# A change to a kernel

A Trainium2 kernel in raw Bass. Each change is traced through the code before it is run; then its result is given, and at the end why.

## The inputs

From the reference program:

~~~python
kernel_name = 'mk_xattn_seq_d4_seqx_r4_3f62eb'
~~~

The reference program's inputs, by name, type and shape:

~~~text
x: float32 [8, 512, 256]
ctx_768: float32 [8, 64, 192]
L0_xattn_Wq1: float32 [256, 1024]
L0_xattn_Wk1: float32 [256, 1024]
L0_xattn_Wv1: float32 [256, 1024]
L0_xattn_Wo1: float32 [1024, 256]
L0_xattn_bo1: float32 [256]
L0_xattn_Wq2: float32 [256, 1024]
L0_xattn_Wk2: float32 [192, 1024]
L0_xattn_Wv2: float32 [192, 1024]
L0_xattn_Wo2: float32 [1024, 256]
L0_xattn_bo2: float32 [256]
L0_xattn_Wp: float32 [256, 2048]
L0_xattn_bp: float32 [2048]
L0_xattn_W2: float32 [1024, 256]
L0_xattn_b2: float32 [256]
L0_xattn_g1: float32 [256]
L0_xattn_be1: float32 [256]
L0_xattn_g2: float32 [256]
L0_xattn_be2: float32 [256]
L0_xattn_g3: float32 [256]
L0_xattn_be3: float32 [256]
L1_xattn_pre_w1: float32 [192, 256]
L1_xattn_pre_w2: float32 [256, 256]
L1_xattn_norm_w: float32 [4, 256]
L1_xattn_in_proj_w: float32 [4, 1024, 256]
L1_xattn_conv_w: float32 [4, 512, 4]
L1_xattn_conv_b: float32 [4, 512]
L1_xattn_x_proj_w: float32 [4, 48, 512]
L1_xattn_dt_proj_w: float32 [4, 512, 16]
L1_xattn_dt_proj_b: float32 [4, 512]
L1_xattn_A_log: float32 [4, 512, 16]
L1_xattn_D_param: float32 [4, 512]
L1_xattn_out_proj_w: float32 [4, 256, 512]
L1_xattn_final_norm_w: float32 [256]
L2_xattn_ln1_w: float32 [256]
L2_xattn_ln1_b: float32 [256]
L2_xattn_ln2_w: float32 [192]
L2_xattn_ln2_b: float32 [192]
L2_xattn_ln3_w: float32 [256]
L2_xattn_ln3_b: float32 [256]
L2_xattn_Wq: float32 [256, 256]
L2_xattn_Wkv: float32 [192, 512]
L2_xattn_Wproj: float32 [256, 256]
L2_xattn_bproj: float32 [256]
L2_xattn_W1: float32 [256, 1024]
L2_xattn_b1: float32 [1024]
L2_xattn_W2: float32 [1024, 256]
L2_xattn_b2: float32 [256]
L3_xattn_Wq: float32 [256, 256]
L3_xattn_bq: float32 [256]
L3_xattn_Wk: float32 [256, 192]
L3_xattn_bk: float32 [256]
L3_xattn_Wv: float32 [256, 192]
L3_xattn_bv: float32 [256]
L3_xattn_Wd: float32 [256, 256]
L3_xattn_bd: float32 [256]
L3_xattn_g_q: float32 [256]
L3_xattn_be_q: float32 [256]
L3_xattn_g_kv: float32 [192]
L3_xattn_be_kv: float32 [192]
~~~

## The kernel

This version passes the check below. Parts that the changes do not touch are left out, as marked.

~~~python
from contextlib import ExitStack
import concourse.bass as bass
from concourse import mybir
F32 = mybir.dt.float32
ALU = mybir.AluOpType
ACT = mybir.ActivationFunctionType
AX = mybir.AxisListType
P = 128
B, T, D, DC = 8, 512, 256, 192
PRE, S1 = 64, 576
KD = D // P
M = 64
# ... lines 13 to 16 left out
LAYERS, DI, DS, DTR, TAPS = 4, 512, 16, 16, 4
# ... lines 18 to 34 left out
        self.before, self.n = 0, n
# ... lines 36 to 40 left out
        self.before, self.n = i * share + start, 0
class Core:
    def __init__(self, nc, ctx, dram):
        self.nc, self.ctx, self.dram, self.taken = nc, ctx, dram, []
        sb = lambda name, shape: ctx.enter_context(nc.sbuf_tensor(name, shape, F32))
        self.X = sb("X", [P, KD, B, S1])
        self.C = sb("C", [P, 2, B * M])
# ... lines 48 to 53 left out
        self.banks = ctx.enter_context(nc.psum_tensor("banks", [P, 8, 512], F32))
# ... lines 55 to 63 left out
    def sem(self, name):
        self.taken.append(self.nc.alloc_semaphore(name=name))
# ... lines 66 to 123 left out
        last = e.tensor_tensor(centred[0:r, k, :], ap, core.lane_v[0:r, 0:N], ALU.subtract)
# ... lines 125 to 129 left out
        last = e.scalar_tensor_tensor(out=out[0:r, k, :], in0=centred[0:r, k, :], scalar=core.v(g, k)[0:r, :],
                                      in1=std[0:r, :], op0=ALU.mult, op1=ALU.mult)
# ... lines 132 to 135 left out
        last = e.activation(squared[0:r, k, :], centred[0:r, k, :], ACT.Square)
    last.then_inc(nm.squared, 1)
def norm_root_act(e, core, nm, ln, S, n, std, N):
# ... lines 139 to 142 left out
    e.activation(std, lane, ACT.Exp, scale=-0.5).then_inc(ln.s_free, 1)
# ... lines 144 to 147 left out
        last = e.activation(out[0:r, k, :], out[0:r, k, :], ACT.Identity, bias=core.v(be, k)[0:r, :])
# ... lines 149 to 155 left out
    norm_scale_dve(e, core, nm, ln, S(), [r for r, _ in x], centred, std, out, g)
# ... lines 157 to 164 left out
UNITS = 2
LAG = 2
PAIRS = H0 // 2
def self_attention(core):
# ... lines 169 to 200 left out
    with core.nc.Block() as block:
        @block.sync
        def _(e):
# ... lines 204 to 210 left out
            e.dma_start(core.C[:, 0, :], d["ctxT"][0:P]).then_inc(core.loaded, 16)
            for r in (0, DC - P):
                e.dma_start(core.C[r:r + DC - P, 1, :], d["ctxT"][P:DC]).then_inc(core.loaded, 16)
            load_weights(e, core, 1, [(0, d["L0_xattn_Wq2"]), (2048, d["L0_xattn_Wk2"]), (4096, d["L0_xattn_Wv2"]),
                                      (6144, d["L0_xattn_Wo2"])])
            for at, n in ((2048, "Wk2"), (4096, "Wv2")):
                e.dma_start(core.weights[1][DC - P:2 * (DC - P), at + INNER:at + 2 * INNER], d[f"L0_xattn_{n}"][P:DC, :]).then_inc(core.w_loaded[1], 16)
# ... lines 218 to 328 left out
        def _(e):
# ... lines 330 to 338 left out
            def body(b, more):
                V.round(b, V_SHARE, V_BEGIN)
                for m in range(0, 8, 2):
                    e.wait_ge(ln.v_full, V(1))
                    e.tensor_scalar(q[:, m, :], core.lane_v, DH0 ** -0.5, None, ALU.mult).then_inc(ln.v_free, 1)
# ... lines 344 to 359 left out
                def reciprocal(h, u):
                    slot = 2 * (h % 2) + u
                    e.wait_ge(exp_done, b * (H0 * UNITS) + (h * UNITS + u + 1))
                    e.reciprocal(rsum[:, slot, :], sums[:, slot, :]).then_inc(rsum_ready, 1)
# ... lines 364 to 404 left out
        def _(e):
# ... lines 406 to 410 left out
            def take_key(m):
                e.wait_ge(ln.s_full, S(1))
                e.activation(k_[:, m, :], core.lane_s, ACT.Copy).then_inc(ln.s_free, 1)
                S.add()
            def take_mixed(p):
                e.wait_ge(ln.s_full, S(1))
                e.activation(q[:, p, :], core.lane_s, ACT.Copy).then_inc(ln.s_free, 1)
# ... lines 418 to 420 left out
            def body(b, more):
                S.round(b, S_SHARE, S_BEGIN)
                for m in range(1, 8, 2):
                    e.wait_ge(ln.s_full, S(1))
                    e.activation(q[:, m, :], core.lane_s, ACT.Copy, scale=DH0 ** -0.5).then_inc(ln.s_free, 1)
# ... lines 426 to 428 left out
                def take_turned(g, u):
                    t = 2 * (g % 2) + u
                    e.wait_ge(t_full, b * (4 * H0) + (4 * g + 2 * u + 2))
                    e.activation(probsT[:, 1, :, t * P:(t + 1) * P],
                                 core.banks[:, 5, :].rearrange("p (k q) -> p k q", k=4), ACT.Copy).then_inc(ts_free, 1)
                def exponential(h, u):
                    slot = 2 * (h % 2) + u
# ... lines 436 to 441 left out
                for h in range(H0 + LAG):
# ... lines 443 to 453 left out
                    if h in VALUES_AT:
                        for t in VALUES_AT[h]:
                            e.wait_ge(ln.s_full, S(1))
                            e.activation(v_[:, t, 512:1024], core.lane_s, ACT.Copy).then_inc(ln.s_free, 1)
# ... lines 458 to 463 left out
                    if more and g == VARIANCE_HEAD:
# ... lines 465 to 467 left out
                        e.activation(core.lane_s, core.lane_s, ACT.Exp, scale=-0.5).then_inc(nm.rstd, 1)
# ... lines 469 to 479 left out
        def _(e):
            for b in range(B):
                for n in range(H0 * UNITS):
                    slot = n % (2 * UNITS)
# ... lines 484 to 488 left out
def cross_attention_0(core):
# ... lines 490 to 523 left out
    banks = core.banks
# ... lines 525 to 534 left out
    S = in_turn([("var", 0)] + [(what, b + d) for b in range(B + 1) for what, d in (("var", 1), ("out1", -1)) if 0 <= b + d < B])
# ... lines 536 to 566 left out
    with core.nc.Block() as block:
# ... lines 568 to 596 left out
        def _(e):
            def scale(b):
                s_lane_read(e, ("var", b))
                own = normed[:, b % 2]
                e.tensor_tensor(own, own, std.unsqueeze(1).to_broadcast([P, KD, T]), ALU.mult).then_inc(nm.scaled, 1)
            scale(0)
            for n in range(TILES):
# ... lines 604 to 606 left out
                e.tensor_tensor(view, view, rowsum[:, t, :].unsqueeze(2).to_broadcast([P, heads, M]), ALU.mult).then_inc(p_ready, 1)
# ... lines 608 to 711 left out
        def _(e):
# ... lines 713 to 728 left out
            for i in range(FOLDED_K, MADE, 2):
                room(e, i)
                e.tensor_scalar(destination(i), source(i), width ** -0.5, None, ALU.mult).then_inc(copied[0], 1)
# ... lines 732 to 755 left out
        def _(e):
# ... lines 757 to 759 left out
            def root(b):
# ... lines 761 to 763 left out
                e.activation(std, lane_s, ACT.Exp, scale=-0.5).then_inc(ln.s_free, 1)
# ... lines 765 to 777 left out
            for i in range(1, FOLDED_K, 2):
                room(e, i)
                e.activation(destination(i), source(i), ACT.Copy).then_inc(copied[1], 1)
# ... lines 781 to 784 left out
            for i in range(FOLDED_K + 1, MADE, 2):
                room(e, i)
                e.activation(destination(i), source(i), ACT.Copy, scale=width ** -0.5).then_inc(copied[1], 1)
            for n in range(TILES + BEHIND_T):
                b, t = divmod(n, QT)
                if n < TILES:
                    e.wait_ge(shifted, n + 1)
                    e.activation(probs[:, t, :], probs[:, t, :], ACT.Exp).then_inc(exp_done, 1)
# ... lines 793 to 804 left out
def feed_forward(core, name, side, w1, w2, norm, b1, b2, gated, prefetch, beside=None, opening=None):
# ... lines 806 to 821 left out
    bank = lambda i: core.banks[:, 2 * groups[i][0] + nth(i) % 2, :]
    MEAN_AT, VARIANCE_AT = len(groups) // 4, len(groups) // 2
    before = lambda lane, i: sum(which == lane for which, _ in groups[:i])
# ... lines 825 to 828 left out
    with core.nc.Block() as block:
# ... lines 830 to 887 left out
        def _(e):
# ... lines 889 to 894 left out
            def body(b, more):
                V.round(b, V_SHARE, 1)
                S.round(b, S_SHARE, 1)
                for i, (which, m) in enumerate(groups):
# ... lines 899 to 906 left out
                    if gated:
                        e.wait_ge(ln.s_free, S())
                        e.scalar_tensor_tensor(out=hidden[:, m, :], in0=bank(i), scalar=core.v(b1, m), in1=gate[:, m % 2, :],
                                               op0=ALU.add, op1=ALU.mult).then_inc(ln.v_free, 1)
# ... lines 911 to 959 left out
class Prepend:
    def __init__(self, core, hidden):
        self.core, self.hidden = core, hidden
        self.hidden_full, self.gated = core.sem("pre_hidden_full"), core.sem("pre_gated")
        self.out_full, self.kept = core.sem("pre_out_full"), core.sem("pre_kept")
        self.w1, self.w2 = wview(core, 0, 6144, 2, D), wview(core, 0, 6656, 2, D)
    def project(self, e):
        core = self.core
        for m in range(KD):
            for k, r in enumerate(CROWS):
                mm = e.matmul(core.banks[:, m, :], self.w1[0:r, k, m * P:(m + 1) * P], core.C[0:r, k, :], start=(k == 0), stop=(k == 1))
            mm.then_inc(self.hidden_full, 1)
        e.wait_ge(self.gated, KD)
# ... lines 973 to 976 left out
        e.wait_ge(self.kept, KD)
    def gate(self, e):
        for m in range(KD):
            e.wait_ge(self.hidden_full, m + 1)
            e.activation(self.hidden[:, m, :], self.core.banks[:, m, :], ACT.Silu).then_inc(self.gated, 1)
    def keep(self, e):
        for m in range(KD):
            e.wait_ge(self.out_full, m + 1)
            e.tensor_copy(self.core.X[:, m, :, 0:PRE], self.core.banks[:, 2 + m, :].rearrange("p (b t) -> p b t", b=B)).then_inc(self.kept, 1)
def feed_forward_0(core):
    d = core.dram
    feed_forward(core, "ff0", 0, wview(core, 0, 0, 2, 2048), wview(core, 0, 4096, 8, D), ("g3", "be3"), "bp", "b2_0", True,
                 lambda e: load_mamba(e, core), lambda e: fold_taps(e, core), Prepend)
class Second:
    def __init__(self, core):
        name = "cross2"
        _, at = core.area(0, 4 * KD * T)
        self.context, at = core.area(at, 2, B * M)
        self.ctx_squared, at = core.area(at, 2, B * M)
        self.ctx_std, at = core.area(at, B * M)
        self.k_all, at = core.area(at, KD, B * M)
        self.v_all, at = core.area(at, B // 2, D)
        self.kblk, at = core.area(at, 2, KD, 8 * M)
# ... lines 1000 to 1024 left out
def bring_keys(e, two, b):
    for h in range(8):
        e.dma_start(two.kblk[HW2 * h:HW2 * h + HW2, b % 2, :, h * M:h * M + M],
                    two.k_all[HW2 * h:HW2 * h + HW2, :, b * M:(b + 1) * M]).then_inc(two.keys_in[b % 2], 16)
def bring_values(e, two, b):
    for h in range(2):
        own, f = slice(h * M, h * M + M), h * HW2
        e.dma_start(two.vblk[own, b % 2, :, f:f + HW2], two.v_heads[b % 2 * M:b % 2 * M + M, b // 2, :, f:f + HW2]) \
            .then_inc(two.values_in[b % 2], 16)
def cross_attention_2(core):
# ... lines 1035 to 1045 left out
    probs, at = core.area(at, QT, heads * M)
# ... lines 1047 to 1058 left out
    banks = core.banks
# ... lines 1060 to 1069 left out
    S = in_turn([("var", 0), ("query", 0)] + [
        (what, b + d) for b in range(B + 1) for what, d in (("var", 1), ("mix", -1), ("query", 1)) if 0 <= b + d < B and (what, b + d) != ("var", 0)] + [("out1", B - 1)])
# ... lines 1072 to 1083 left out
    with core.nc.Block() as block:
        @block.sync
        def _(e):
# ... lines 1087 to 1092 left out
            load_weights(e, core, 0, [(2048, core.dram["L2_xattn_W1"]), (4096, core.dram["L2_xattn_W2"])])
# ... lines 1094 to 1100 left out
        def _(e):
            def scale(b):
                s_lane_read(e, ("var", b))
                e.tensor_tensor(normed, centred[:, b % 2], std.unsqueeze(1).to_broadcast([P, KD, T]), ALU.mult).then_inc(nm.scaled, 1)
            scale(0)
            for n in range(TILES):
                b, t = divmod(n, QT)
                if b + 1 < B and t == 0:
                    scale(b + 1)
                view = groups(probs[:, t, :])
                e.wait_ge(rsum_ready, n + 1)
                e.tensor_tensor(view, view, rowsum[:, t, :].unsqueeze(2).to_broadcast([P, heads, M]), ALU.mult).then_inc(p_ready, 1)
# ... lines 1113 to 1202 left out
        def _(e):
# ... lines 1204 to 1216 left out
            for n in range(TILES + BEHIND_T):
                b, t = divmod(n, QT)
                if n < TILES:
# ... lines 1220 to 1224 left out
                    e.tensor_tensor(groups(probs[:, t, :]), groups(scores_of(n)), rowmax[:, t, :].unsqueeze(2).to_broadcast([P, heads, M]),
# ... lines 1226 to 1243 left out
        def _(e):
# ... lines 1245 to 1247 left out
            def root(b):
# ... lines 1249 to 1251 left out
                e.activation(std, lane_s, ACT.Exp, scale=-0.5).then_inc(ln.s_free, 1)
            def affine(b):
                e.wait_ge(nm.scaled, b + 1)
                for k in range(KD):
                    last = e.activation(normed[:, k, :], normed[:, k, :], ACT.Identity, scale=core.v("l1w", k), bias=core.v("l1b", k))
                last.then_inc(nm.ready, 1)
            def take_query(b):
                v_lane_full(e, ("query", b))
                e.activation(q[:, 0, :], lane_v, ACT.Copy, scale=width ** -0.5).then_inc(ln.v_free, 1)
                s_lane_full(e, ("query", b))
                e.activation(q[:, 1, :], lane_s, ACT.Copy, scale=width ** -0.5).then_inc(ln.s_free, 1)
            def take_mixed(b):
                v_lane_full(e, ("mix", b))
                e.activation(mixed[:, 0, :], lane_v, ACT.Copy).then_inc(ln.v_free, 1)
                s_lane_full(e, ("mix", b))
                e.activation(mixed[:, 1, :], lane_s, ACT.Copy).then_inc(ln.s_free, 1)
# ... lines 1268 to 1273 left out
            for n in range(TILES + BEHIND_T):
                b, t = divmod(n, QT)
                if n < TILES:
                    e.wait_ge(shifted, n + 1)
                    e.activation(probs[:, t, :], probs[:, t, :], ACT.Exp).then_inc(exp_done, 1)
# ... lines 1279 to 1284 left out
                if n >= BEHIND_T:
                    s = (n - BEHIND_T) % QT
                    e.wait_ge(t_full, n - BEHIND_T + 1)
                    e.activation(probsT[:, :, s * P:(s + 1) * P], banks[:, 4:6, :].rearrange("p a (c q) -> p (a c) q", c=4), ACT.Copy) \
# ... lines 1289 to 1297 left out
def load_second(e, core):
    d = core.dram
    kv = d["L2_xattn_Wkv"]
    load_weights(e, core, 0, [(512, kv[:, 0:D]), (1024, kv[:, D:2 * D]), (0, d["L2_xattn_Wq"]), (1536, d["L2_xattn_Wproj"])])
    core.second.w_count = core.w_count[0]
def load_last(e, core):
    d = core.dram
    load_weights(e, core, 1, [(0, d["L3_Wq"]), (512, d["L3_Wk"]), (1024, d["L3_Wv"]), (1536, d["L3_Wd"])])
def last_attention(core):
# ... lines 1307 to 1312 left out
    probs, at = core.area(at, 2, QT, 2 * M)
# ... lines 1314 to 1316 left out
    banks = core.banks
# ... lines 1318 to 1326 left out
    with core.nc.Block() as block:
# ... lines 1328 to 1341 left out
        def _(e):
# ... lines 1343 to 1350 left out
            def scores(p):
                if p >= 2:
                    e.wait_ge(added, 4 * (p - 1))
                for i in range(2):
                    b = 2 * p + i
                    e.wait_ge(centred_ready, b + 1)
                    for t in range(QT):
                        c = (2 * t + i) * M
                        for k in range(KD):
                            mm = e.matmul(banks[:, p % 2, c:c + M], centred[:, b % 4, k, t * P:(t + 1) * P],
                                          kqg[:, k, b * M:(b + 1) * M], start=(k == 0), stop=(k == KD - 1))
# ... lines 1362 to 1377 left out
            def mix(p):
                e.wait_ge(t_copied, p + 1)
                for i in range(4):
                    f, r = i // 2, M * (i % 2)
                    e.matmul(o_bank(p, i), vo[r:r + M, p, f * P:(f + 1) * P], probsT[r:r + M, :], start=True, stop=True).then_inc(o_full, 1)
# ... lines 1383 to 1391 left out
        def _(e):
# ... lines 1393 to 1398 left out
            def shift(p):
                groups = lambda a: a.rearrange("p (g m) -> p g m", m=M)
                spread = lambda a: a.unsqueeze(2).to_broadcast([P, 8, M])
# ... lines 1402 to 1406 left out
                e.tensor_tensor(groups(own), groups(banks[:, p % 2, :]), spread(rstd[:, p % 2, :]), ALU.mult).then_inc(soft, 1)
                e.wait_ge(soft, soft_at(p, "scaled"))
                e.tensor_tensor(probs[:, p % 2], probs[:, p % 2], offset[:, p, :].unsqueeze(1).to_broadcast([P, QT, 2 * M]), ALU.add) \
# ... lines 1410 to 1414 left out
            def normalise(p):
                own = probs[:, p % 2].rearrange("p t (g m) -> p (t g) m", m=M)
# ... lines 1417 to 1421 left out
                e.tensor_tensor(own, own, rowsum.unsqueeze(2).to_broadcast([P, 8, M]), ALU.mult).then_inc(soft, 1)
# ... lines 1423 to 1438 left out
        def _(e):
# ... lines 1440 to 1444 left out
            def root(p):
# ... lines 1446 to 1449 left out
                e.activation(rstd[:, p % 2, :], lane, ACT.Exp, scale=-0.5).then_inc(rooted, 1)
# ... lines 1451 to 1454 left out
            for p in range(pairs):
                own = probs[:, p % 2]
                e.wait_ge(soft, soft_at(p, "shifted"))
                e.activation(own, own, ACT.Exp).then_inc(exp_done, 1)
# ... lines 1459 to 1465 left out
                e.activation(probsT, banks[:, 3, :], ACT.Copy).then_inc(t_copied, 1)
TC = 512
CHUNKS = B * S1 // TC
STEPS = LAYERS * CHUNKS
BODIES = 2 * CHUNKS
UN = 64
PAIRS_N = UN // 2
GROUPS = DI // 64
SP_ = DS // 2
BY_POOL = ((0, 5), (0, 3, 6), (0, 4), (0, 2, 4))
NQ = sum(len(a) for a in BY_POOL)
ND = PAIRS_N - NQ
RING, BEHIND = 6, 3
# ... lines 1479 to 1493 left out
def vec_from(core, layer, first, last):
    return layer_of(core.dram["layer_vec"], layer)[:, LW[first][0]:LW[last][0] + LW[last][1]]
# ... lines 1496 to 1501 left out
def load_raw(e, core, layer):
    rows = core.dram["conv_rows"][layer]
    e.dma_start(fold_part(core, layer, TAPS - 1), core.dram["in_w"][layer].rearrange("(k p) n -> p k n", p=P)[:, :, 0:DI]) \
# ... lines 1505 to 1508 left out
def fold_taps(e, core):
    for layer in range(LAYERS):
        raw, taps = fold_part(core, layer, TAPS - 1), [fold_part(core, layer, j) for j in range(TAPS - 1)]
        e.wait_ge(core.taps_raw[layer % 2], RAW_LOAD * (layer // 2 + 1))
        for tap in taps:
            e.tensor_tensor(tap[:, 1, :], raw[:, 1, :], tap[:, 0, :], ALU.mult).then_inc(core.taps_folded, 1)
        e.wait_ge(core.taps_folded, layer * 7 + 3)
        for tap in taps:
            e.tensor_tensor(tap[:, 0, :], raw[:, 0, :], tap[:, 0, :], ALU.mult).then_inc(core.taps_folded, 1)
        e.wait_ge(core.taps_folded, layer * 7 + 6)
        e.tensor_tensor(raw, raw, fold_row(core, layer).unsqueeze(1).to_broadcast([P, KD, DI]), ALU.mult).then_inc(core.taps_folded, 1)
# ... lines 1520 to 1526 left out
def load_z(e, core, layer):
    e.dma_start(part(core, ZW_AT, KD, DI), tiled(core.dram["in_w"], layer)[:, :, DI:]).then_inc(core.z_loaded, 16)
def load_middle(e, core, layer):
    e.dma_start(part(core, XW_AT, KI, 48), tiled(core.dram["x_w"], layer)).then_inc(core.middle_loaded, 16)
    e.dma_start(core.weights[1][0:DTR, DTW_AT:DTW_AT + DI], layer_of(core.dram["dt_w"], layer)).then_inc(core.middle_loaded, 16)
    e.dma_start(layer_vec(core, "dt_b", "A_log"), vec_from(core, layer, "dt_b", "A_log")).then_inc(core.middle_loaded, 16)
def load_out(e, core, layer):
    e.dma_start(part(core, OUT_AT, KI, D), tiled(core.dram["out_w"], layer)).then_inc(core.out_loaded, 16)
# ... lines 1535 to 1537 left out
    core.first_loaded, core.middle_loaded = core.sem("first_loaded"), core.sem("middle_loaded")
    core.out_loaded, core.z_loaded = core.sem("out_loaded"), core.sem("z_loaded")
    core.taps_raw = [core.sem("taps_raw0"), core.sem("taps_raw1")]
    core.taps_folded, core.taps_stored = core.sem("taps_folded"), core.sem("taps_stored")
    core.taps = core.nc.dram_tensor("mamba_taps", (LAYERS, P, TAPS * KD * DI), F32, kind="Internal").ap()
# ... lines 1543 to 1554 left out
def val(N, per, off):
    l, j = N
    return l * (BODIES * per) + (j * per + off)
def table(*names):
    return {name: i for i, name in enumerate(names)}
LANE_V = table("E3", "C", "H1", "H2", "F0", "E1")
LANE_S = table("B0", "G", "H0", "H3", "E0", "E2")
LANE_Y = table("B1", "F2", "F1", "F3")
BEFORE_V, BEFORE_S = table("C", "E1"), table("E0", "E2")
V_BASE, S_BASE = len(BEFORE_V) + len(LANE_V), len(BEFORE_S) + len(LANE_S)
def v_at(N, name):
    return BEFORE_V[name] + 1 if N[1] == -2 else val(N, len(LANE_V), V_BASE + LANE_V[name] + 1)
def s_at(N, name):
    return BEFORE_S[name] + 1 if N[1] == -2 else val(N, len(LANE_S), S_BASE + LANE_S[name] + 1)
def v_before(N, name):
# ... lines 1570 to 1575 stand in the diff
    dt_rep, at = core.area(at, 2, 2, TC)
    u_rep, at = core.area(at, 2, 2, TC)
    x, at = core.area(at, 2, KI, TC)
    z, at = core.area(at, 2, KI, TC)
    dt, at = core.area(at, KI, TC)
    u, at = core.area(at, KI, TC)
    normed, at = core.area(at, 2, KD, TC + TAPS - 1)
    xdbl, at = core.area(at, TC)
    state, at = core.area(at, UN)
    decay, at = core.area(at, UN)
# ... lines 1586 to 1590 left out
    bc = core.weights[0][:, 0:SP_ * 2 * TC].rearrange("p (a c t) -> p a c t", a=SP_, c=2)
# ... lines 1592 to 1597 left out
    banks = core.banks
# ... lines 1599 to 1602 left out
    chunk = lambda c: X[:, :, (c % CHUNKS) * TC:(c % CHUNKS + 1) * TC]
    scratch = core.nc.dram_tensor("mamba_bc", (2, 2, DS, TC), F32, kind="Internal").ap()
    ln = Lanes(core, "mamba")
    S = lambda name: core.sem(f"mamba_{name}")
    set_up, cleared = S("set_up"), S("cleared")
    decay_exp, decay_ready, decay_set = S("decay_exp"), S("decay_ready"), S("decay_set")
    diag_ready = S("diag_ready")
    squared_ready, rstd, silu = S("squared"), S("rstd"), S("silu")
    bc_stored = S("bc_stored")
    bc_ready = [S(f"bc_ready{a}") for a in range(SP_ // 2)]
# ... lines 1613 to 1629 stand in the diff
    y_at = lambda N, name: val(N, len(LANE_Y), len(LANE_Y) + LANE_Y[name] + 1)
    y_free_at = lambda N, name: val(N, KI - 1, {"F3": 3, "F2": 4, "F1": 5}[name])
    early_at = lambda N, d=0: val(N, 1, 3 + d)
    u_done_at = lambda N, pair, d: val(N, KI, KI + 2 * pair + d)
    rep_at = lambda N, k: val(N, 256, 128 * (k // 2 + 1))
    previous = lambda N: (N[0], N[1] - 1)
    following = lambda N: (N[0], N[1] + 1)
    ring_pair = lambda n, j: ring[:, (n * PAIRS_N + j) % RING]
# ... lines 1638 to 1641 left out
    def project_x(e, m, half, c, lane, nb, full):
        p = reset_of(c)
        for j in ((3, 2), (1, 0))[half]:
            d = TAPS - 1 - j
            for a, b in ([(0, TC)] if p is None or d == 0 else [(0, p), (p + d, TC)] if p else [(d, TC)]):
                for k in range(KD):
                    mm = e.matmul(lane[:, a:b], conv_w[j][:, k, m * P:(m + 1) * P], nb[:, k, a + j:b + j],
                                  start=(d == 0 and k == 0), stop=(j == 0 and b == TC and k == KD - 1))
# ... lines 1650 to 1663 left out
    def mean_pe(e, N, nb):
        e.wait_ge(ln.v_free, v_before(N, "C"))
# ... lines 1666 to 1669 left out
    def late_pe(e, N, j, c, xi, nb, gone):
# ... lines 1671 to 1675 left out
        if j == PE_B[1]:
            if N[1] >= 0:
                e.wait_ge(gated, gated_at(previous(N), KI - 1))
# ... lines 1679 to 1694 left out
        if j == G_AT[0]:
            e.wait_ge(ln.s_free, s_before(N, "G"))
            e.wait_ge(silu, val(N, 2, 4))
# ... lines 1698 to 1705 left out
        if j == PE_F[2]:
            if N[1] >= 0:
                e.wait_ge(gated, gated_at(N, 0))
            project_z(e, N, 2, ybank[0], nb).then_inc(y_full, 1)
        if j == PE_F[1]:
            if N[1] >= 0:
                e.wait_ge(gated, gated_at(N, 1))
# ... lines 1713 to 1718 left out
        if j == PE_F[3]:
            if N[1] >= 0:
                e.wait_ge(gated, gated_at(N, 2))
# ... lines 1722 to 1724 left out
    def early_pe(e, N, j, c, nb):
        if j == PE_C:
            mean_pe(e, N, nb)
        if j == E_AT[0][0]:
            e.wait_ge(ln.s_free, s_before(N, "E0"))
            e.wait_ge(ln.v_free, v_at(N, "C"))
# ... lines 1731 to 1753 left out
    def soft_plus(e, N, pair):
        if N[1] >= 0:
            for s in range(2):
                e.wait_ge(rep_in[s], rep_at(N, 2 * pair))
        ts, tv = ((0, 1), (3, 2))[pair]
        e.wait_ge(ln.s_full, s_at(N, f"H{ts}"))
# ... lines 1760 to 1775 stand in the diff
        xc = chunk(c + CHUNKS - 1)[:, m, :] if N[1] >= 0 else scrap[:, 18 + 2 * m:20 + 2 * m]
        if m == 0:
            e.wait_ge(ln.s_full, s_at(N, "B0"))
            e.activation(xc, lane_s if N[1] >= 0 else lane_s[:, 0:2], ACT.Copy).then_inc(ln.s_free, 1)
        else:
            e.wait_ge(y_full, y_at(N, "B1"))
            e.activation(xc, ybank[1] if N[1] >= 0 else ybank[1][:, 0:2], ACT.Copy).then_inc(y_added, 1)
    def late_act(e, N, n, i, c, xi, zi, zn):
        if i == F_OUT[3] and N[1] >= 0:
            e.wait_ge(y_full, y_at(previous(N), "F3"))
            e.activation(zn[:, 3, :], ybank[0], ACT.Copy).then_inc(y_free, 1)
        if i == E_OUT[1]:
            e.wait_ge(ln.v_full, v_at(previous(N), "E1"))
            e.activation(xi[:, 1, :], lane_v, ACT.Identity, bias=lv("conv_b", 1)).then_inc(ln.v_free, 1)
        if i == E_OUT[2]:
            e.wait_ge(ln.s_full, s_at(previous(N), "E2"))
# ... lines 1792 to 1795 left out
        if i == SILU_AT[1]:
            if N[1] >= 0:
                e.wait_ge(y_free, y_free_at(N, "F3"))
                e.wait_ge(ln.v_free, v_at(previous(N), "F0"))
# ... lines 1800 to 1803 left out
        if i == SILU_AT[0]:
            e.wait_ge(ln.v_free, v_at(N, "E3"))
            e.wait_ge(ln.s_free, s_at(previous(N), "E2"))
# ... lines 1807 to 1811 left out
        if i == G_OUT:
            e.wait_ge(ln.s_full, s_at(N, "G"))
            if N[1] >= 0:
                e.wait_ge(bc_stored, val(N, 16, 16))
            e.activation(xdbl[0:48, :], lane_s[0:48, :], ACT.Copy).then_inc(ln.s_free, 1)
# ... lines 1817 to 1821 left out
        if i == F_OUT[2]:
            e.wait_ge(y_full, y_at(N, "F2"))
            e.activation(zi[:, 2, :], ybank[0], ACT.Copy).then_inc(y_free, 1)
        if i == F_OUT[1]:
            e.wait_ge(y_full, y_at(N, "F1"))
            e.activation(zi[:, 1, :], ybank[1], ACT.Copy).then_inc(y_free, 1)
        if i == F_OUT[0]:
            e.wait_ge(ln.v_full, v_at(N, "F0"))
            e.activation(zi[:, 0, :], lane_v, ACT.Copy).then_inc(ln.v_free, 1)
    SQUARE_AT, RSTD_AT, SCALE_AT = 5, (21, 23), 26
    def early_act(e, N, i, c, xe, nb, nb_before):
        if i == SQUARE_AT:
            if N[1] != -2:
                e.activation(nb[:, :, 0:TAPS - 1], nb_before[:, :, TC:], ACT.Copy)
            e.activation(nb[:, :, TAPS - 1:], chunk(c + 2), ACT.Square).then_inc(squared_ready, 1)
        if i == RSTD_AT[0]:
            e.wait_ge(ln.v_full, v_at(N, "C"))
            e.activation(lane_v, lane_v, ACT.Ln, bias=core.eps[:]).then_inc(rstd, 1)
        if i == RSTD_AT[1]:
            e.wait_ge(rstd, val(N, 2, 5))
            e.activation(lane_v, lane_v, ACT.Exp, scale=-0.5).then_inc(rstd, 1)
# ... lines 1843 to 1845 left out
    def early_dve(e, N, i, c, nb):
        if i == SCALE_AT:
            e.wait_ge(rstd, val(N, 2, 6))
        if i in (SCALE_AT, SCALE_AT + 1):
            k = i - SCALE_AT
            last = e.scalar_tensor_tensor(out=nb[:, k, TAPS - 1:], in0=chunk(c + 2)[:, k, :], scalar=lv("norm", k), in1=lane_v,
                                          op0=ALU.mult, op1=ALU.mult)
            if k == 1:
                last.then_inc(ln.v_free, 1)
    def gate(e, N, k, zi):
        e.wait_ge(summed, summed_at(N, SP_ * (k + 1) - 1))
        if k == 0:
            e.wait_ge(silu, val(N, 2, 3))
# ... lines 1859 to 1865 stand in the diff
        e.activation(decay_next, layer_vec(core, "A_log", "A_log"), ACT.Exp).then_inc(decay_exp, 1)
    def bound_decay(e):
        e.tensor_tensor(decay_next, decay_next, tiny.to_broadcast([P, UN]), ALU.add).then_inc(decay_ready, 1)
    def times_x(e, N, pair, xi, c):
        e.wait_ge(ln.s_free, s_at(N, ("H0", "H3")[pair]))
        e.wait_ge(ln.v_free, v_at(N, ("H1", "H2")[pair]))
        at = slice(2 * pair, 2 * pair + 2)
        e.tensor_tensor(u[:, at, :], dt[:, at, :], xi[:, at, :], ALU.mult).then_inc(u_done, 1)
        e.wait_ge(u_done, u_done_at(N, pair, 1))
        p = reset_of(c)
        e.tensor_tensor(scrap[:, 12:14] if p is None else dt[:, at, p], far, core.one[:, 0:2], ALU.mult).then_inc(u_done, 1)
    def build_diag(e):
        e.tensor_tensor(diag, core.ident[:].unsqueeze(1).to_broadcast([P, KI, P]),
                        layer_vec(core, "D", "D").unsqueeze(2).to_broadcast([P, KI, P]), ALU.mult).then_inc(diag_ready, 1)
    def spread_dt(e, k):
        s = k % 2
        for h in range(2):
            for q in range(2):
                e.dma_start(dt_rep[64 * q:64 * q + 64, s, h, :], dt[64 * h:64 * h + 64, k, :]).then_inc(rep_in[s], 16)
    def spread_u(e, k):
        s = k % 2
        for h in range(2):
            for q in range(2):
                e.dma_start(u_rep[64 * q:64 * q + 64, s, h, :], u[64 * h:64 * h + 64, k, :]).then_inc(rep_in[s], 16)
    def store_bc(e, N, b):
        e.wait_ge(ln.s_free, s_at(N, "G"))
# ... lines 1892 to 1897 stand in the diff
            store_bc(e, (0, -1), 0)
            e.wait_ge(bc_stored, 16)
            for a in range(2):
                for q in range(2):
                    load_bc(e, (0, -1), a, q, 0)
            e.wait_ge(u_done, u_done_at((0, -1), 0, 2))
            spread_dt(e, 0)
            spread_u(e, 0)
            for a in range(2, SP_):
# ... lines 1907 to 1909 left out
            for l in range(LAYERS // 2):
                for j in range(BODIES):
                    N, c = (l, j), j % CHUNKS
                    layer = l * 2 + j // CHUNKS
                    after = (l * 2 + 2) % LAYERS if j >= CHUNKS else l * 2 + 1
# ... lines 1915 to 1920 stand in the diff
                    spread_dt(e, 2)
                    spread_u(e, 2)
                    if c == CHUNKS - 2:
                        load_first(e, core, after)
                    store_bc(e, N, (j + 1) % 2)
                    e.wait_ge(scanned, scanned_at(N, 31))
                    spread_dt(e, 3)
                    e.wait_ge(bc_stored, val(N, 16, 32))
# ... lines 1929 to 1933 left out
                    e.wait_ge(scanned, scanned_at(N, 47))
# ... lines 1935 to 1937 left out
                    for a in range(SP_):
                        pair = 3 * SP_ + a
                        if by_pool(pair):
                            e.wait_ge(prod_q, prod_q_at(N, pair))
                        else:
                            e.wait_ge(prod_d, prod_d_at(N, pair))
                        load_bc(e, N, a, 0, (j + 1) % 2)
                        load_bc(e, N, a, 1, (j + 1) % 2)
            for a in range(SP_ // 2):
# ... lines 1947 to 1952 stand in the diff
            e.wait_ge(core.out_loaded, OUT_LOAD * (LAYERS + 1))
        @block.tensor
        def _(e):
            e.wait_ge(set_up, SET_UP)
            e.wait_ge(core.first_loaded, FIRST_LOAD)
            for j in range(PAIRS_N):
# ... lines 1959 to 1962 left out
            for j in range(PAIRS_N):
# ... lines 1964 to 1967 left out
            for l in range(LAYERS // 2):
                for n in range(BODIES):
                    N, c = (l, n), n % CHUNKS
                    layer = l * 2 + n // CHUNKS
                    for j in range(PAIRS_N):
                        k, a = j // SP_, j % SP_
# ... lines 1974 to 1987 left out
                        if by_pool(j):
# ... lines 1989 to 1991 left out
                        for h in range(2):
                            mm = e.matmul(ybank[k % 2][64 * h:64 * h + 64, :], fold, ring_pair(n, j)[:, h, :], start=False, stop=(a == SP_ - 1))
                        mm.then_inc(summed, 1)
            N = (LAYERS // 2, 0)
            e.wait_ge(gated, gated_at(previous(N), KI - 1))
# ... lines 1997 to 2001 left out
        def _(e):
            e.memset(state, 0.0).then_inc(set_up, 1)
# ... lines 2004 to 2009 left out
            e.memset(scrap[:, 3:4], 0.0).then_inc(gated, 1)
# ... lines 2011 to 2017 left out
            for l in range(LAYERS // 2):
                for n in range(BODIES):
                    N, c = (l, n), n % CHUNKS
                    layer = l * 2 + n // CHUNKS
                    for i in range(UN):
                        j, h = i // 2, i % 2
                        k, a = j // SP_, j % SP_
# ... lines 2025 to 2027 left out
                        for f in range(KI - 1):
                            if i == 16 * (f + 1) + 7:
                                gate(e, N, f, z[:, n % 2])
                        if i == 7:
                            gate(e, previous(N), KI - 1, z[:, (n + 1) % 2])
# ... lines 2033 to 2039 stand in the diff
                            times_c(e, N, n, j - 1, 1)
                        if h == 1 and not by_pool(j):
                            e.wait_ge(scanned, scanned_at(N, i - 1))
                            times_c(e, N, n, j, 0)
                        if h == 1 and j == PAIRS_N - 1 and not by_pool(j):
                            e.wait_ge(scanned, scanned_at(N, i))
                            times_c(e, N, n, j, 1)
            N = (LAYERS // 2, 0)
            gate(e, previous(N), KI - 1, z[:, (BODIES - 1) % 2])
            for m in range(KD):
                e.wait_ge((ln.s_full, ln.v_full)[m], (s_at(previous(N), "E2"), v_at(previous(N), "E1"))[m] + 1)
# ... lines 2051 to 2053 left out
        def _(e):
# ... lines 2055 to 2063 left out
            for l in range(LAYERS // 2):
                for n in range(BODIES):
                    N, c = (l, n), n % CHUNKS
                    layer = l * 2 + n // CHUNKS
                    if c == 0:
                        e.wait_ge(da_full, da_full_at(previous(N), UN - 1))
                        e.wait_ge(decay_ready, layer + 1)
                        e.activation(decay, decay_next, ACT.Copy, scale=-1.0).then_inc(decay_set, 1)
                        e.wait_ge(decay_set, layer + 1)
                    for i in range(UN):
                        j, h = i // 2, i % 2
                        k, a = j // SP_, j % SP_
# ... lines 2076 to 2084 stand in the diff
                            e.wait_ge(core.first_loaded, layer * FIRST_LOAD + 2 * FIRST_LOAD)
                        late_act(e, N, n, i, c, x[:, (n + 1) % 2], z[:, (n + 1) % 2], z[:, n % 2])
                        early_act(e, N, i, c, x[:, n % 2], normed[:, n % 2], normed[:, (n + 1) % 2])
                        if c == CHUNKS - 1 and i == 41:
                            next_decay_act(e)
        @block.gpsimd
        def _(e):
# ... lines 2092 to 2100 left out
            for l in range(LAYERS // 2):
                for n in range(BODIES):
                    N, c = (l, n), n % CHUNKS
                    layer = l * 2 + n // CHUNKS
                    for j in range(PAIRS_N):
                        k, a = j // SP_, j % SP_
                        if k == 0:
                            e.wait_ge(bc_ready[a // 2], val(N, 64, 64))
                        if a == 0:
                            e.wait_ge(rep_in[k % 2], rep_at(N, k))
                        e.wait_ge(summed, val(N, PAIRS_N, j + 1))
                        e.tensor_tensor(ring_pair(n, j), u_rep[:, k % 2], bc[:, a, 0, :].unsqueeze(1).to_broadcast([P, 2, TC]), ALU.mult) \
                            .then_inc(fed, 1)
                        q = j - BEHIND
                        if q >= 0 and by_pool(q):
                            e.wait_ge(kept, prod_q_at(N, q))
                            e.tensor_tensor(ring_pair(n, q), ring_pair(n, q), bc[:, q % SP_, 1, :].unsqueeze(1).to_broadcast([P, 2, TC]), ALU.mult) \
# ... lines 2118 to 2127 left out
def final_norm(core):
    two, last = Second(core), Third(core)
    core.second, core.third = two, last
# ... lines 2131 to 2135 left out
    banks = core.banks
    with core.nc.Block() as block:
# ... lines 2138 to 2146 left out
        def _(e):
# ... lines 2148 to 2154 left out
            for k, r in CTX_ROWS:
                mm = e.matmul(banks[:, 0, :], core.mean_c[0:r, :], core.C[0:r, k, :], start=(k == 0), stop=(k == 1))
# ... lines 2157 to 2223 left out
        def _(e):
            def root(b):
# ... lines 2226 to 2230 left out
                e.activation(lane(b), lane(b), ACT.Exp, scale=-0.5).then_inc(rooted, 1)
# ... lines 2232 to 2243 left out
            e.activation(two.ctx_std, banks[:, 1, :], ACT.Exp, scale=-0.5).then_inc(two.ctx_act, 1)
# ... lines 2245 to 2255 left out
            e.activation(two.k_all[:, 1, :], banks[:, 3, :], ACT.Copy).then_inc(two.copied[1], 1)
# ... lines 2257 to 2261 left out
            e.activation(two.v_all[:, 2:4, :], banks[:, 5, :].rearrange("p (a n) -> p a n", a=2), ACT.Copy).then_inc(two.copied[1], 1)
            root(6)
            e.wait_ge(last.made, MADE["v1"])
            e.activation(last.vT[:, 1, :], banks[:, 3, :], ACT.Copy).then_inc(last.act, 1)
            root(7)
            for m in range(KD):
                e.wait_ge(last.made, MADE["q0"] + m)
                e.activation(last.kq[:, m, :], banks[:, m, :], ACT.Copy).then_inc(last.act, 1)
            e.wait_ge(last.made, MADE["o1"])
            e.activation(last.vo[:, 2:4, :], banks[:, 5, :].rearrange("p (a n) -> p a n", a=2), ACT.Copy).then_inc(last.act, 1)
        @block.vector
        def _(e):
            def scale(b):
                e.wait_ge(rooted, b + 1)
                for k in range(KD):
                    x = core.X[:, k, b, PRE:S1]
                    done = e.scalar_tensor_tensor(out=x, in0=x, scalar=core.v("final", k), in1=lane(b), op0=ALU.mult, op1=ALU.mult)
                done.then_inc(scaled, 1)
            e.wait_ge(two.ctx_full, 1)
            for k, r in CTX_ROWS:
                done = e.tensor_tensor(two.context[0:r, k, :], core.C[0:r, k, :], banks[0:r, 0, :], ALU.subtract)
            done.then_inc(two.ctx_dve, 1)
            ones = core.one[:, 0:1].to_broadcast([P, P])
            for k in range(KD):
                e.tensor_scalar(last.beq_rep[:, k, :], ones, core.v("beq", k), None, ALU.mult)
                e.tensor_scalar(last.bq_rep[:, k, :], ones, core.v("bq", k), None, ALU.mult)
            scale(0)
            scale(1)
            e.wait_ge(two.ctx_act, 3)
            e.wait_ge(two.ctx_dve, 1)
            for to, gain, ready in ((last.context, "gkv", last.dve), (two.context, "l2w", two.ctx_dve)):
                for k, r in CTX_ROWS:
                    done = e.scalar_tensor_tensor(out=to[0:r, k, :], in0=two.context[0:r, k, :], scalar=core.v(gain, k)[0:r, :],
                                                  in1=two.ctx_std[0:r, :], op0=ALU.mult, op1=ALU.mult)
                done.then_inc(ready, 1)
            scale(2)
            scale(3)
            e.wait_ge(two.kv_full, 1)
            e.tensor_copy(two.k_all[:, 0, :], banks[:, 2, :]).then_inc(two.copied[0], 1)
            scale(4)
# ... lines 2302 to 2305 left out
            scale(5)
            e.wait_ge(last.made, MADE["v0"])
            e.tensor_copy(last.vT[:, 0, :], banks[:, 2, :]).then_inc(last.dve, 1)
            scale(6)
            scale(7)
            for m in range(KD):
                e.wait_ge(last.act, MADE_ACT["q0"] + m)
                e.tensor_scalar(last.kqg[:, m, :], last.kq[:, m, :], core.v("gq", m), None, ALU.mult).then_inc(last.dve, 1)
# ... lines 2314 to 2321 left out
def start(core):
    d = core.dram
    c_ready = core.const_ready
    with core.nc.Block() as block:
# ... lines 2326 to 2331 left out
        def _(e):
            e.memset(core.mean_d[:], 1.0 / D).then_inc(c_ready, 1)
            e.memset(core.mean_c[:], 1.0 / DC).then_inc(c_ready, 1)
# ... lines 2335 to 2342 left out
def build(nc, dram, out):
    with ExitStack() as ctx:
        core = Core(nc, ctx, dram)
        core.out = out
        start(core)
        for stage in STAGES:
            first = len(core.taken)
            stage(core)
            if stage is mamba:
                core.release(first)
def layouts(i):
    import numpy as np
    cols = lambda a, w=P: np.asarray(a).reshape(-1, w).T
    def tall(a):
        return np.concatenate([np.asarray(a), np.zeros(2 * P - DC, np.float32)]).reshape(2, P).T
# ... lines 2358 to 2360 left out
    layer_parts = {
        "norm": per_layer(g("L1_xattn_norm_w")[..., None]), "conv_b": per_layer(g("L1_xattn_conv_b")[..., None]),
        "dt_b": per_layer(g("L1_xattn_dt_proj_b")[..., None]),
        "D": per_layer(g("L1_xattn_D_param")[..., None]), "A_log": g("L1_xattn_A_log").reshape(LAYERS, GROUPS, 64, SP_, 2).transpose(0, 4, 2, 1, 3).reshape(LAYERS, P, -1),
# ... lines 2365 to 2377 left out
    a = {
        "xT": g("x").transpose(2, 0, 1), "ctxT": g("ctx_768").transpose(2, 0, 1).reshape(DC, B * M),
# ... lines 2380 to 2391 left out
def kernel(**inputs):
# ... lines 2393 to 2396 left out
    dram = {n: nc.dram_tensor(f"in_{n}", a.shape, F32, kind="ExternalInput").ap() for n, a in arrays.items()}
    out = nc.dram_tensor("out_T", (D, B, T), F32, kind="ExternalOutput").ap()
    build(nc, dram, out)
    r = run_bass_kernel_spmd(nc, [{f"in_{n}": a for n, a in arrays.items()}], core_ids=[0])
    return r.results[0]["out_T"].transpose(1, 2, 0)
~~~

## The check

Each version is built for the chip and then run in the instruction-level simulator with its race detector on. The run must end, and the outputs must be finite and agree with the reference within bounds. A version can fail by a data race, a semaphore race, a deadlock, NaN or inf, wrong values, a read of memory that it has not written, or a refusal by the build. The simulator fills memory that was never written with NaN and refuses most reads of bytes that still belong to an earlier tile. The race detector takes semaphore waits and drains, with what follows from them, as order. Queue order serves between TensorE's matmuls and transposes, except in the row-tile case below; on another engine it does not order a compute instruction's write after an earlier compute instruction's read, whatever the distance. It also counts as data races, when nothing orders them, two engines on one PSUM bank and 32-partition quadrant, reads included; two matmuls from different row tiles of one tiling mode into one bank and quadrant; and two Pool instructions in which different Q7 cores both read or both write the same 16 partitions, the cores being counted from each operand's start partition. A wait on an engine's compute instruction covers its earlier compute instructions. Most reads of SBUF or PSUM bytes last written under another tensor's name are refused, padding included.

## Change 1, to the kernel above

~~~diff
--- before.py
+++ after.py
@@ -1570,6 +1570,15 @@
     return BEFORE_V[name] if N[1] == -2 else val(N, len(LANE_V), V_BASE + LANE_V[name])
 def s_before(N, name):
     return BEFORE_S[name] if N[1] == -2 else val(N, len(LANE_S), S_BASE + LANE_S[name])
+def decay_slots():
+    slot, earlier, last = [], [], [None, None, None]
+    for g in range(STEPS * PAIRS_N):
+        slots = range(3) if g < (STEPS - 1) * PAIRS_N else range(2)
+        s = min(slots, key=lambda t: -1 if last[t] is None else last[t])
+        slot.append(s)
+        earlier.append(last[s])
+        last[s] = g
+    return slot, earlier
 def mamba(core):
     at = 0
     ring, at = core.area(at, RING, 2, TC)
@@ -1613,17 +1622,22 @@
     u_done, kept, saved = S("u_done"), S("kept"), S("saved")
     rep_in = [S("rep_in0"), S("rep_in1")]
     da_full, fed, scanned, prod_d, prod_q, summed = S("da_full"), S("fed"), S("scanned"), S("prod_d"), S("prod_q"), S("summed")
-    gated = S("gated")
+    gated, context_back = S("gated"), S("context_back")
     y_full, y_free, y_added = S("y_full"), S("y_free"), S("y_added")
     by_pool = lambda j: j % SP_ in BY_POOL[j // SP_]
     d_index = lambda j: sum(not by_pool(i) for i in range(j))
     q_index = lambda j: sum(by_pool(i) for i in range(j))
-    slot_of = lambda i: 2 * (i // 2 % 2) + i % 2
+    slot, earlier = decay_slots()
+    decays = [banks[:, 0:2, :], banks[:, 2:4, :], core.C]
+    pair_at = lambda N, j: val(N, PAIRS_N, j)
+    decay_pair = lambda N, j: decays[slot[pair_at(N, j)]]
+    step_of = lambda g: (0, g // PAIRS_N)
+    last_in_c = max(g for g in range(STEPS * PAIRS_N) if slot[g] == 2)
     da_full_at = lambda N, i: val(N, UN, i + 1)
     fed_at = lambda N, j: val(N, PAIRS_N, j + 2)
     scanned_at = lambda N, i: val(N, UN, i + 1)
     prod_d_at = lambda N, j: val(N, ND, d_index(j) + 3)
-    saved_at = lambda N, j: val(N, ND, d_index(j) + 3)
+    saved_at = lambda N, j: val(N, ND, d_index(j) + 1)
     prod_q_at = lambda N, j: val(N, NQ, q_index(j) + 1)
     summed_at = lambda N, j: val(N, PAIRS_N, j + RING + 1)
     gated_at = lambda N, k: val(N, KI, k + 3)
@@ -1760,16 +1774,23 @@
         e.activation(dt[:, ts, :], lane_s, ACT.Softplus, bias=lv("dt_b", ts)).then_inc(ln.s_free, 1)
         e.wait_ge(ln.v_full, v_at(N, f"H{tv}"))
         e.activation(dt[:, tv, :], lane_v, ACT.Softplus, bias=lv("dt_b", tv)).then_inc(ln.v_free, 1)
-    def slots_free(e, N, n, j):
-        M, j = (N, j - 2) if j >= 2 else (previous(N), PAIRS_N + j - 2)
-        m = n if M[1] == N[1] else n - 1
-        if N[1] >= 0 and by_pool(j):
-            e.wait_ge(scanned, scanned_at(M, 2 * j + 1))
-            e.activation(state[:, 2 * j:2 * j + 2], ring_pair(m, j)[:, :, TC - 1], ACT.Copy).then_inc(kept, 1)
-        elif N[1] >= 0:
-            s = slot_of(2 * j)
+    def keep_state(e, g):
+        M, j = step_of(g), g % PAIRS_N
+        e.wait_ge(scanned, scanned_at(M, 2 * j + 1))
+        if by_pool(j):
+            e.activation(state[:, 2 * j:2 * j + 2], ring_pair(M[1], j)[:, :, TC - 1], ACT.Copy).then_inc(kept, 1)
+        else:
+            e.activation(state[:, 2 * j:2 * j + 2], decay_pair(M, j)[:, :, TC - 1], ACT.Copy).then_inc(saved, 1)
+    def slots_free(e, N, j):
+        g = earlier[pair_at(N, j)]
+        if g is None:
+            return
+        before = earlier[pair_at(N, j) - 1]
+        for m in range(0 if before is None else before + 1, g + 1):
+            keep_state(e, m)
+        M, j = step_of(g), g % PAIRS_N
+        if not by_pool(j):
             e.wait_ge(prod_d, prod_d_at(M, j))
-            e.activation(state[:, 2 * j:2 * j + 2], banks[:, s:s + 2, TC - 1], ACT.Copy).then_inc(saved, 1)
             e.wait_ge(saved, saved_at(M, j))
     RESIDUAL = (19, 18)
     def residual(e, N, m, c):
@@ -1859,7 +1880,7 @@
         e.tensor_tensor(zi[:, k, :], ybank[k % 2], zi[:, k, :], ALU.mult).then_inc(gated, 1)
     def times_c(e, N, n, j, h):
         i = 2 * j + h
-        last = e.tensor_tensor(ring_pair(n, j)[:, h, :], banks[:, slot_of(i), :], bc[:, j % SP_, 1, :], ALU.mult)
+        last = e.tensor_tensor(ring_pair(n, j)[:, h, :], decay_pair(N, j)[:, h, :], bc[:, j % SP_, 1, :], ALU.mult)
         if h == 1:
             last.then_inc(prod_d, 1)
     def next_decay_act(e):
@@ -1892,6 +1913,12 @@
         e.dma_start(scratch[b].rearrange("c s t -> (c s) t"), xdbl[DTR:DTR + 2 * DS, :]).then_inc(bc_stored, 16)
     def load_bc(e, N, a, q, b):
         e.dma_start(bc[64 * q:64 * q + 64, a, :, :], scratch[b][:, 2 * a + q, :].partition_broadcast(64)).then_inc(bc_ready[a // 2], 16)
+    def reload_context(e):
+        M, j = step_of(last_in_c), last_in_c % PAIRS_N
+        e.wait_ge(saved, saved_at(M, j)) if not by_pool(j) else e.wait_ge(scanned, scanned_at(M, 2 * j + 1))
+        e.dma_start(core.C[:, 0, :], core.dram["ctxT"][0:P]).then_inc(context_back, 16)
+        for r in (0, DC - P):
+            e.dma_start(core.C[r:r + DC - P, 1, :], core.dram["ctxT"][P:DC]).then_inc(context_back, 16)
     with core.nc.Block() as block:
         @block.sync
         def _(e):
@@ -1915,6 +1942,8 @@
                     e.wait_ge(summed, summed_at(previous(N), PAIRS_N - 1))
                     spread_dt(e, 1)
                     spread_u(e, 1)
+                    if pair_at(N, 0) == (STEPS - 1) * PAIRS_N:
+                        reload_context(e)
                     if c == CHUNKS - 1:
                         load_z(e, core, after)
                     e.wait_ge(scanned, scanned_at(N, 15))
@@ -1947,6 +1976,7 @@
                 e.wait_ge(bc_ready[a], 64 * (STEPS + 1))
             e.wait_ge(rep_in[0], 128 * (2 * STEPS + 1))
             e.wait_ge(rep_in[1], 128 * 2 * STEPS)
+            e.wait_ge(context_back, 48)
             e.wait_ge(core.first_loaded, FIRST_LOAD * (LAYERS + 1))
             e.wait_ge(core.z_loaded, Z_LOAD * (LAYERS + 1))
             e.wait_ge(core.middle_loaded, MIDDLE_LOAD * (LAYERS + 1))
@@ -2033,7 +2063,7 @@
                         if h == 0:
                             e.wait_ge(fed, fed_at(N, j))
                         e.wait_ge(da_full, da_full_at(N, i))
-                        da, ub = banks[:, slot_of(i), :], ring_pair(n, j)[:, h, :]
+                        da, ub = decay_pair(N, j)[:, h, :], ring_pair(n, j)[:, h, :]
                         e.tensor_tensor_scan(ub if by_pool(j) else da, da, ub, state[:, i:i + 1], ALU.mult, ALU.add).then_inc(scanned, 1)
                         if h == 0 and j > 0 and not by_pool(j - 1):
                             e.wait_ge(scanned, scanned_at(N, i - 1))
@@ -2076,9 +2106,9 @@
                         if i % 16 == 0:
                             e.wait_ge(rep_in[k % 2], rep_at(N, k))
                         if h == 0:
-                            slots_free(e, N, n, j)
+                            slots_free(e, N, j)
                         f = (2 * k + h) * SP_ + a
-                        e.activation(banks[:, slot_of(i), :], dt_rep[:, k % 2, h, :], ACT.Exp, scale=decay[:, f:f + 1]).then_inc(da_full, 1)
+                        e.activation(decay_pair(N, j)[:, h, :], dt_rep[:, k % 2, h, :], ACT.Exp, scale=decay[:, f:f + 1]).then_inc(da_full, 1)
                         if c == CHUNKS - 1 and i == H_OUT[0]:
                             e.wait_ge(core.middle_loaded, layer * MIDDLE_LOAD + 2 * MIDDLE_LOAD)
                         if c == CHUNKS - 2 and i == E_OUT[0]:
~~~

### Trace

1. Hunks in order.
   - `decay_slots()`: gives each pair g one of three slots, two in the last step, and the slot's previous user.
   - Semaphores and tables: adds `context_back`. `decays` maps slots 0 and 1 to PSUM banks 0-1 and 2-3, and slot 2 to SBUF `core.C`. `saved_at` goes from +3 to +1.
   - `keep_state`/`slots_free`: the state copy moves from pair g+2 to the next user of the slot, and its waits change.
   - `times_c`, scan and Exp: address `decay_pair(N, j)[:, h, :]`.
   - `reload_context`: three DMAs into `core.C` in the last step, `context_back` 48 awaited at the end.

2. Slot arithmetic. CHUNKS = 8*576/512 = 9, STEPS = 36, so there are 1152 pairs. The first trips give g=0→0, 1→1, 2→2, then 3→0 with `earlier` 0, 4→1 with 1, 5→2 with 2. Up to 1119 the slot is g%3. At the last step, `last` = [1119, 1117, 1118]. Pair 1120 takes slot 1 (earlier 1117), 1121 takes slot 0 (earlier 1119), and 1122 takes slot 1 (earlier 1120). `earlier` increases throughout, so the ranges in `slots_free` cover every pair once: at 1120 pair 1117, at 1121 pairs 1118 and 1119. No pair is skipped.

3. Does `step_of(g) = (0, g // 32)` break indices for l=1? `val` is linear with 18 bodies per l, so (0, 18+n) gives the same counts as (1, n). `ring_pair(M[1], j)` uses (M[1]*32+j)%6, and 18*32 = 576 is 96*6, so the slot is unchanged. Closed.

4. `saved` counts. The old code saved pairs 30 and 31 of the step before the first, which explains +3. The new code returns on `g is None`, so the first non-pool pair, j=1, raises `saved` to 1, and `saved_at((0,0),1)` = 0+1 = 1. For `kept`, pair 0 gives 1 and `prod_q_at` is 1. Pairs 30 and 31 are not in `BY_POOL[3] = (0, 2, 4)`, so nothing was dropped from `kept`. `prod_d_at` keeps +3, and its opening increments are not touched by the diff.

5. Can the delayed copy deadlock with Pool? Pool at j waits for `kept` of q = j-3 only after issuing `fed` of j. ACT copies q at pair q+3 = j, after `scanned` of q, which needs older `fed` and `da_full`. At the end of an ordinary step q=28 is kept at pair 31. In the last step it is kept at pair 30. No cycle appears in these lines.

6. Does the scan of a later step find its state? Pairs 29 to 31 are kept at pairs 0 to 2 of the next step, and the scans that use them wait for a later `da_full` from ACT, which covers ACT's earlier copies. The copy waits for both scans of its pair before overwriting the initial values. Ordered.

7. `core.C` is [128, 2, 512] and a decay slot is [128, 2, 512], both float32. Exp writes all 128 partitions of each half before the scan reads it, ordered by `da_full`. VectorE scan and multiply operands in SBUF all start at partition 0. Legal.

8. The reload. `last_in_c` = 1118, step 34, j=30, non-pool, so Sync waits for `saved_at`. That proves the ACT copy, not the DVE `times_c` of pair 1118. The line before, `e.wait_ge(summed, summed_at(previous(N), PAIRS_N - 1))`, covers fold matmuls that consumed the products of pairs up to 1119, assuming the PE waits left out remain as before. ACT saves 1118 at pair 1121, which needs nothing issued after the reload. The three DMAs write disjoint regions: half 0, then rows 0-63 and 64-127 of half 1. The final wait of 48 equals 3*16. Closed for later context readers.

9. The order of the state copy. The removed branch was `e.wait_ge(prod_d, prod_d_at(M, j))`, then the ACT copy from `banks[:, s:s + 2, TC - 1]`. Now `keep_state` does only `e.wait_ge(scanned, scanned_at(M, 2 * j + 1))` and then reads `decay_pair(M, j)[:, :, TC - 1]`. The `prod_d` wait comes after it, in `slots_free`. Is anything else on PSUM banks 0-3 reading at that time?

10. First case: step 0, j=1, g=1, non-pool since `BY_POOL[0] = (0, 5)`, slot 1, banks 2-3. ACT copies it at g=4, where `earlier` is 1. It waits for `scanned` 4, then reads banks 2 and 3 over 128 partitions. DVE at i=3 issues the scan whose completion makes `scanned` 4, then waits for `scanned_at(N, 2)` = 3 and issues `times_c(1, 0)`, which reads bank 2. At i=4, after the next scan, it issues `times_c(1, 1)`, which reads bank 3 and raises `prod_d`. Both multiplies follow the scan ACT waited for, and nothing printed makes ACT wait for either before its copy.

11. Could another ACT wait imply it? Before the copy at g=4, ACT's slot wait at g=3 concerns pair 0, a pool pair, and gives only its scan. Up to that copy `rep_in` is waited for only at i%16 == 0. Some `late_act` waits are left out, but the pattern repeats: g=9 is j=9, k=1, a=1, non-pool, slot 0. It is copied at g=12 after `scanned` 20, while `times_c(9, 0)` and `times_c(9, 1)` read banks 0 and 1. The prior `prod_d` waits reach only pair 8 or earlier. A chain for every such pair would need an outside wait at each one.

12. Is read against read harmless? The Trainium skill's PSUM page says ScalarE-read with VectorE-read on one bank and quadrant raises a collision and returns wrong data, even at different columns. The check counts reads too. For slot 2 in SBUF the same pair of reads is harmless, but slots 0 and 1 are PSUM.

13. Weighed: indices, counts, `core.C` reuse and the reload close. The unordered ACT copy against DVE `times_c` in the same PSUM bank remains. It arises from the first step and recurs in most non-pool pairs of slots 0 and 1. Forecast: a data race through a PSUM bank conflict.

Verdict before the run: it fails with a data race (chance of passing: 6 in 100).

### Result

The version failed with a data race.

~~~text
PsumBankConflict: PSUM bank conflict (core 0): Activation READ(banks) and the earlier DVE READ(banks) both use PSUM bank 2, partitions 0-31, and nothing orders them: the earlier instruction is DVE instruction #1280 and engine Activation is only synchronized with DVE instructions through #1279.
Prior Instruction I-22771 : DVE TensorTensor wait:S[mamba_scanned]>=3 out=[dt.float32@work_set+1024:[[25728, 128], [1, 512]]] in=[dt.float32@banks_set+1024:[[4096, 128], [1, 512]], dt.float32@weights0_set+1536:[[8192, 128], [1, 512]]] op=AluOpType.mult 
Current Instruction I-32214 : ACT Activation wait:S[mamba_scanned]>=4 out=[dt.float32@work_set+25102:[[25728, 128], [1, 2]]] in=[dt.float32@banks_set+1535:[[4096, 128], [512, 2]], 0, 1, 0] func=ActivationFunctionType.Copy  update:S[mamba_saved]++1
~~~

## Trying a fix

Steps 9 and 10 found this fault: ACT's copy `I-32214`, after `scanned` 4, and DVE's multiply `I-22771`, after `scanned` 3, both read bank 2. The repair puts the `prod_d` wait before every non-pool copy in `keep_state`, which also covers pair 1118's copy.

~~~diff
--- before.py
+++ after.py
@@ -1781,4 +1781,5 @@
             e.activation(state[:, 2 * j:2 * j + 2], ring_pair(M[1], j)[:, :, TC - 1], ACT.Copy).then_inc(kept, 1)
         else:
+            e.wait_ge(prod_d, prod_d_at(M, j))
             e.activation(state[:, 2 * j:2 * j + 2], decay_pair(M, j)[:, :, TC - 1], ACT.Copy).then_inc(saved, 1)
     def slots_free(e, N, j):
@@ -1791,5 +1792,4 @@
         M, j = step_of(g), g % PAIRS_N
         if not by_pool(j):
-            e.wait_ge(prod_d, prod_d_at(M, j))
             e.wait_ge(saved, saved_at(M, j))
     RESIDUAL = (19, 18)
~~~

`prod_d` rises on the second multiply, so its wait orders both bank reads before the copy, and `saved` then orders the copy before Exp. The product of pair g needs at most the first scan of pair g+1, whose Exp precedes the copy at g+2 or g+3, so no cycle arises. No count changes. The remaining risk is a second fault around `core.C` or in left-out lines. Chance of passing: 87 in 100.

The patched version passed the check.

The run confirms that waiting for `prod_d` before each non-pool copy clears the conflict; the patched version was not run on a chip. The patch cures the fault and keeps the three slots and the reload. For pairs in `core.C` the order between the two reads is stricter than needed, so the copy can no longer overlap the second multiply there. No other printed place needs the same mend.

## Why change 1 failed

The deciding rule, in both the check and the Trainium skill's PSUM page, is that two engines on one bank and quadrant conflict even when both only read. The removed `slots_free` kept it by waiting for `prod_d` before the copy. The page measured ScalarE and VectorE reads colliding with an error and mostly wrong data, so a chip would be exposed when they overlap. The chip was not run.

The trace in hindsight. The forecast was right. Steps 9, 10 and 12 decided it. Step 2 is false in "cover every pair once" and "No pair is skipped". The last call, for pair 1151, has `earlier` 1149, so pairs 1150 and 1151 are never copied. That is harmless, since no later scan needs their state. Steps 1 and 6 do not hold at the start of the last step: pair 1118's slot has no next user, and pairs 1118 and 1119 are both copied at pair 1 of that step, pair 1121. The order that step 6 finds still holds. The result settles step 11's doubt for pair 1: no left-out wait ordered ACT there. Step 8 rested on left-out PE waits for the products of pair 1118. In the patched version ACT waits for that pair's `prod_d` before it raises `saved`, so Sync's wait for `saved` covers them too.

To carry over. When a copy out of PSUM moves ahead of a wait on another engine's last reader, check that reader against the copy by bank and quadrant, even if both only read.
